# A change to a kernel

A Trainium2 kernel in raw Bass. Each change is traced through the code before it is run; then its result is given, and at the end why.

## The inputs

The reference program's inputs, by name, type and shape:

~~~text
r_items: int32 [2048]
r_users: int32 [2048]
r_history_users: int32 [2048, 100]
L0_rec_item_table: float32 [12500, 128]
L0_rec_user_table: float32 [62500, 128]
L0_rec_W1: float32 [384, 1024]
L0_rec_b1: float32 [1024]
L0_rec_g1: float32 [1024]
L0_rec_be1: float32 [1024]
L0_rec_a1: float32 [1]
L0_rec_W2: float32 [1024, 512]
L0_rec_b2: float32 [512]
L0_rec_g2: float32 [512]
L0_rec_be2: float32 [512]
L0_rec_a2: float32 [1]
L0_rec_W3: float32 [512, 1]
L0_rec_b3: float32 [1]
~~~

## The kernel

This version passes the check below. Parts that the changes do not touch are left out, as marked.

~~~python
import itertools
from contextlib import ExitStack
import concourse.bass as bass
from concourse import mybir
P = 128
F32 = mybir.dt.float32
I32 = mybir.dt.int32
ALU = mybir.AluOpType
ACT = mybir.ActivationFunctionType
AX_X = mybir.AxisListType.X
GROUP = 4
GROUPS = 4
RING = GROUP * GROUPS
MIN_SLOTS = 20
FIRST_SLOTS = RING + 4 * GROUP
TOP = 8
END_PARTS = ((0, 2), (2, 1))
OWN_SLOTS = 5
DICE_EPS = 0.001
BN_EPS = 1e-05
CHUNK = 256
FILLERS = (10, 8)
SIGNED = 6
def recommender_kernel(nc, items, users, history, item_table, user_table, W1, b1, g1, be1, a1,
                       W2, b2, g2, be2, a2, W3, b3, out):
    B, HIST = history.shape
    N_ITEM, D = item_table.shape
    N_USER = user_table.shape[0]
    D_IN, D1 = W1.shape
    D2 = W2.shape[1]
    TILES = B // P
    KX, M1, M2 = D_IN // P, D1 // P, D2 // P
    spans = [(0, P), (P, P)] + [(b, CHUNK) for b in range(CHUNK, B, CHUNK)]
    N_SPANS = len(spans)
    NARROW = 2
    DIRECT = 4
    QUARTER = 4 * P
    Z_DVE = 2
    FIRST = 2 * P
    Z_POOL = 1
    EARLY = 8
    LOW, HIGH = HIST // 2, HIST - MIN_SLOTS
    BINS = HIGH - LOW + 1
    LAST, LAST_ITEM = N_USER - 1, N_ITEM - 1
    SLOTS = TILES * HIST
    COLS = SLOTS + HIST + 2 * RING
    PAIRS = SLOTS // GROUP + TILES + 1
    assert D == P and D_IN == 3 * P and B % CHUNK == 0 and TILES * P == B
    assert CHUNK == 2 * P and N_USER % 2 == 0 and BINS * TILES <= 512 and 2 * TILES * TILES <= 512
    with ExitStack() as ctx:
        def sb(name, shape, dt=F32):
            return ctx.enter_context(nc.sbuf_tensor(name, shape, dt))
        def sem(name):
            return ctx.enter_context(nc.semaphore(name))
        h1 = sb("h1", [P, M1, B])
        w1 = sb("w1", [P, KX, D1])
# ... lines 57 to 59 left out
        WHOSE, OUT = HIST, HIST + 2
        ROW = HIST + 4
# ... lines 62 to 65 left out
        slot_no = wide[:, at:at + COLS]
# ... lines 67 to 82 left out
        raw = work[:, COLS:COLS + GROUP * PAIRS]
        score = work[:, COLS + GROUP * PAIRS:COLS + 2 * GROUP * PAIRS]
# ... lines 85 to 130 left out
        rows = sb("rows", [P, RING, D])
        dev_sq = rows.rearrange("p j d -> p (j d)")
        assert RING * D >= M1 * CHUNK
        prod = sb("prod", [P, GROUP, D])
# ... lines 135 to 145 left out
        both_T = sb("both_T", [P, 3 * P])
# ... lines 147 to 149 left out
        ones = sb("ones", [P, P])
# ... lines 151 to 155 left out
        over = sb("over", [P, 2])
        bias3 = sb("bias3", [P, 1])
        stats1 = sb("stats1", [P, M1, TILES, 6])
        stats2 = sb("stats2", [P, M2, N_SPANS - 1, 6])
        mv = sb("mv", [P, M1, 2])
        mv_end = sb("mv_end", [P, M1, 2])
        bn_v = sb("bn_v", [P, M1])
        bn_r = sb("bn_r", [P, M1])
        bn_m = sb("bn_m", [P, M1])
        scale1 = sb("scale1", [P, M1])
        shift1 = sb("shift1", [P, M1])
        scale2 = sb("scale2", [P, M2])
        shift2 = sb("shift2", [P, M2])
        col_sum = sb("col_sum", [P, CHUNK])
        sq_sum = sb("sq_sum", [P, CHUNK])
        var_eps = sb("var_eps", [P, 1])
        bn_eps = sb("bn_eps", [P, 1])
        stats3 = sb("stats3", [P, TILES, 6])
        mv3 = sb("mv3", [P, TILES, 2])
        var2 = sb("var2", [P, TILES])
        inv2 = sb("inv2", [P, TILES])
        guess = sb("guess", [P, TILES - EARLY])
        minus_arg = sb("minus_arg", [P, TILES])
        y_sum = sb("y_sum", [P, TILES])
        root_dry = sb("root_dry", [P, 1])
# ... lines 181 to 183 left out
        b1c, g1c, be1c = (par[:, i * M1:(i + 1) * M1] for i in range(3))
        b2c, g2c, be2c, w3c = (par[:, 3 * M1 + i * M2:3 * M1 + (i + 1) * M2] for i in range(4))
        ps = ctx.enter_context(nc.psum_tensor("ps", [P, 8, 512], F32))
# ... lines 187 to 203 left out
        filler_ps = ps[:, 7, 3 * P:4 * P]
        par_ps = ps[:, 2, 256:256 + n_par]
        pooled_ps = ps[:, 1, 0:P]
        quarter_ps = ps[:, 1, :].rearrange("p (q d) -> p q d", d=D)
        l1_ps = ps[:, 2:4, :].rearrange("p a (m b) -> p (a m) b", b=P)
        user_now = ps[:, 4, 0:D]
        turn_ps = ps[:, 5, 0:3 * P]
        l2_ps = [ps[:, 2 * i:2 * i + 2, :].rearrange("p a (m b) -> p (a m) b", b=CHUNK) for i in range(2)]
        idle_ps = ps[:, 0, 0:P]
        avg_ps = [ps[:, 4 + 3 * i, 0:CHUNK] for i in range(2)]
        inv_ps = [ps[:, 5, i * CHUNK:(i + 1) * CHUNK] for i in range(2)]
        var_ps = ps[:, 6, 0:CHUNK]
        counted_ps = [ps[:, i, :] for i in range(3)]
        turned_ps = [ps[:, 3 + i, :] for i in range(2)]
        y_ps = ps[:, 0, 0:TILES]
        weighted_ps = [ps[:, i, :] for i in (5, 6, 7, 1, 2)]
        RING_W = 5
# ... lines 221 to 237 left out
        dried = sem("dried")
# ... lines 239 to 265 left out
        arrived = sem("arrived")
# ... lines 267 to 273 left out
        multiplied = sem("multiplied")
        dotted = sem("dotted")
        scored = sem("scored")
        slot_scaled = sem("slot_scaled")
        rows_free = sem("rows_free")
        end_scaled = sem("end_scaled")
        end_multiplied = sem("end_multiplied")
        end_dotted = sem("end_dotted")
        end_scored = sem("end_scored")
        pair_summed = sem("pair_summed")
        pooled = sem("pooled")
        pooled_kept = sem("pooled_kept")
        l1_done = sem("l1_done")
        l1_kept = sem("l1_kept")
        stats_done = sem("stats_done")
        passed = sem("passed")
        aggregated = sem("aggregated")
        bn_rooted = [sem(f"bn_rooted{n}") for n in (1, 2)]
        bn_step = [sem(f"bn_step{n}") for n in (1, 2)]
# ... lines 293 to 334 left out
        N_CONSTS = 16
        IDS_FIXED_1, IDS_FIXED_2 = 6, 14
        BINS_READ = 29
        N_FIRST, N_IDENT = 2, 4
        def hold(eng, semaphore, value):
            if not isinstance(value, int) or value > 0:
                eng.wait_ge(semaphore, value)
        def hold_apart(eng, semaphore, value):
            hold(eng, semaphore, value)
            if not isinstance(value, int):
                eng.sem_inc(passed, 1)
        def end_of(eng, t):
            return eng.value_load(ends[0:1, t + 1:t + 2], min_val=MIN_SLOTS * (t + 1), max_val=HIST * (t + 1))
        def more_of(eng, i):
            return eng.value_load(more[0:1, i:i + 1], min_val=1, max_val=TILES - OWN_SLOTS)
        def chunk(c):
            return slice(spans[c][0], spans[c][0] + spans[c][1])
        def tiles_of(c):
            return range(spans[c][0] // P, (spans[c][0] + spans[c][1]) // P)
        def dev_of(c):
            return dev[c % 3][:, 0:M1 * spans[c][1]]
        def by_block(flat, m):
            return flat.rearrange("p (m b) -> p m b", m=m)
        def stats_of(c):
            return () if c == 0 else (0, slice(0, CHUNK)) if c == 1 else (c - 1, chunk(c))
        def by_other(c):
            return range(3, M1) if c == 0 else range(0, M1) if c in (2, 4) else range(5, M1) if c == 3 else range(M1 - 2, M1)
        def z_before(q):
            return 0 if q == 0 else 2 * (M2 - Z_DVE) if q == 1 else 2 * (M2 - Z_DVE) + M2 - Z_POOL + (q - 2) * M2
        def others(c):
            return sum(len(by_other(x)) for x in range(1, c + 1))
# ... lines 366 to 422 left out
            def set_flags(i):
                pool.wait_ge(prep, (IDS_FIXED_1, IDS_FIXED_2)[i])
                nc.gpsimd.tensor_scalar(people[:, :, OUT + i], ids_fix[:, i * TILES:(i + 1) * TILES], float((LAST, LAST_ITEM)[i]), None,
                                        ALU.is_equal).then_inc(flags_set, 1)
            def gather_own(i, of, idx):
                nc.gpsimd.indirect_dma_start(of, None, (user_table, item_table)[i],
                                             bass.IndirectOffsetOnAxis(idx, 0)).then_inc(own_landed[i], 16)
# ... lines 430 to 441 left out
            def gather(q, j):
                s = q * GROUP + j
                nc.gpsimd.indirect_dma_start(rows[:, s, :], None, user_table,
                                             bass.IndirectOffsetOnAxis(slot_idx[:, s:s + 1], 0)).then_inc(landed[s], 16)
            def relay(q, count):
                for j in range(GROUP):
                    pool.wait_ge(landed[q * GROUP + j], count)
                    pool.sem_inc(arrived, 1)
# ... lines 450 to 472 left out
            def normalise(c):
                for k in by_other(c):
                    nc.gpsimd.tensor_scalar(h1[:, k, chunk(c)], h1[:, k, chunk(c)], scale1[:, k:k + 1],
                                            shift1[:, k:k + 1], ALU.mult, ALU.add).then_inc(normed_other, 1)
# ... lines 477 to 528 left out
        def _(dve):
# ... lines 530 to 604 left out
            def find_places(t, j, of=slice(0, M1)):
                shape = [P, of.stop - of.start, P]
                nc.vector.scalar_tensor_tensor(places[:, of, j, :],
                                               rank.rearrange("p (m j) -> p m j", j=2)[:, of, j].unsqueeze(2).to_broadcast(shape),
                                               -float(t * P), col_no[:, 0:P].unsqueeze(1).to_broadcast(shape),
                                               ALU.add, ALU.is_equal).then_inc(places_found, 1)
            def find_own_places(i, t):
                shape = [P, OWN_SLOTS, P]
                nc.vector.scalar_tensor_tensor(own_places[i], own_rank[:, i, 0:OWN_SLOTS].unsqueeze(2).to_broadcast(shape),
                                               -float(t * P), col_no[:, 0:P].unsqueeze(1).to_broadcast(shape),
                                               ALU.add, ALU.is_equal).then_inc(own_places_found[i], 1)
                with dve.Fori(0, own_more[i]) as s:
                    hold(dve, more_used[i], own_more[i] * t + s + 1)
                    nc.vector.scalar_tensor_tensor(more_places[i][:, :], own_rank[:, i, bass.ds(s + OWN_SLOTS, 1)].to_broadcast([P, P]),
                                                   -float(t * P), col_no[:, 0:P],
                                                   ALU.add, ALU.is_equal).then_inc(more_found[i], 1)
# ... lines 621 to 631 left out
            def find_top(t, before):
                hold_apart(dve, keys_cut, before)
                nc.vector.max(top[:, :], ranked[:, t % 2, 0:HIST]).then_inc(top_found, 1)
            def hand_top(col, before):
                hold(dve, top_found, before + 1)
                nc.vector.tensor_scalar(stream[:, bass.ds(col, TOP)], top[:, :], -1.0, float(LAST), ALU.mult, ALU.add).then_inc(sorted_out, 1)
            def cut_top(t, before):
                hold_apart(dve, sorted_out, before + 1)
                of = ranked[:, t % 2, 0:HIST]
                nc.vector.match_replace(of, top[:, :], of, 0.0).then_inc(keys_cut, 1)
# ... lines 642 to 665 left out
            dve.wait_ge(prep, 42)
            nc.vector.tensor_tensor_scan(ends_f[:, 1:TILES + 1], ones[:, 0:TILES], slots[:, :], 0.0, ALU.mult, ALU.add).then_inc(prep, 1)
            dve.wait_ge(prep, 43)
            nc.vector.tensor_copy(ends[:, :], ends_f[:, :]).then_inc(plan_ready, 1)
            nc.vector.tensor_copy(tile_slots[:, :], slots[:, :]).then_inc(plan_ready, 1)
            dve.wait_ge(plan_ready, 2)
            def slots_of(t):
                return dve.value_load(tile_slots[0:1, t:t + 1], min_val=MIN_SLOTS, max_val=HIST)
            def rounds_of(slots):
                return (slots + (TOP - 1)) >> 3
# ... lines 676 to 696 left out
            def layer1_stats(t):
                dve.wait_ge(l1_kept, M1 * (t + 1))
                for m in range(M1):
                    nc.vector.bn_stats(stats1[:, m, t, :], h1[:, m, t * P:(t + 1) * P]).then_inc(stats_done, 1)
            def weigh(g, t, op, bound, feed=False, round_no=None):
                hold(dve, arrived, g * GROUP + GROUP)
                at = bass.ds((g & (GROUPS - 1)) * GROUP, GROUP)
# ... lines 704 to 709 left out
                hold(dve, multiplied, g + (t + 1))
                nc.vector.tensor_reduce(raw[:, pair], prod[:, :, :], AX_X, ALU.add).then_inc(dotted, 1)
                if round_no is not None:
                    hand_top(col, sorted_before[t] + round_no)
# ... lines 714 to 716 left out
                if round_no is not None:
                    cut_top(t + 1, sorted_before[t] + round_no)
                if feed:
                    nc.vector.tensor_copy(slot_idx[:, at], stream[:, bass.ds(g * GROUP + RING, GROUP)]).then_inc(idx_ready, 1)
            next_slots = slots_of(1)
            def weigh_end(g, t, bound):
                for i, (j, n) in enumerate(END_PARTS):
                    hold(dve, arrived, g * GROUP + (j + n))
                    part = bass.ds(g * GROUP + (t * GROUP + j), n)
                    nc.vector.tensor_tensor(prod[:, j:j + n, :], rows[:, bass.ds((g & (GROUPS - 1)) * GROUP + j, n), :],
                                            user_now.unsqueeze(1).to_broadcast([P, n, D]), ALU.mult).then_inc(end_multiplied, 1)
                    dve.wait_ge(end_multiplied, i + 1)
                    nc.vector.tensor_reduce(raw[:, part], prod[:, j:j + n, :], AX_X, ALU.add).then_inc(end_dotted, 1)
                    dve.wait_ge(end_dotted, i + 1)
                    nc.vector.scalar_tensor_tensor(score[:, part], slot_no[:, bass.ds(g * GROUP + j, n)], bound, raw[:, part],
                                                   ALU.is_lt, ALU.mult).then_inc(end_scored, 1)
            sorted_before = [first_rounds]
            for t in range(TILES):
                last = t + 1 == TILES
                if t:
                    begin.append(dve.snap(begin[t] + next_slots))
                if t and not last:
# ... lines 739 to 767 left out
                def group(r):
                    if isinstance(r, int) and not t:
                        return r
                    return (dve.snap(r + g0) if t else r).with_bounds(max_val=HIST * (t + 1) // GROUP - 1)
                from_begin = ends_f[:, t:t + 1]
                if last:
                    for i in range(GROUPS):
                        weigh(group(i), t, ALU.is_ge, from_begin, True)
                        if i in (1, 2):
                            dve.wait_ge(stats_done, M1 * (t - 1))
                            for m in range((i - 1) * 4, i * 4):
                                nc.vector.bn_aggr(mv[:, m, :], stats1[:, m, 0:t - 1, :].rearrange("p t s -> p (t s)")).then_inc(bn_step[0], 1)
                    layer1_stats(t - 1)
                    dve.wait_ge(stats_done, M1 * t)
                    means = stats1[:, :, t - 1, :].rearrange("p m (h s) -> p m h s", s=3)[:, :, :, 1]
                    nc.vector.tensor_tensor(means, means, b1c.unsqueeze(2).to_broadcast([P, M1, 2]), ALU.subtract).then_inc(bn_step[0], 1)
                    with dve.Fori(GROUPS, g1 - g0) as r:
                        weigh(group(r), t, ALU.is_ge, from_begin, True)
                elif t == 0:
                    rounds = rounds_of(next_slots)
                    sorted_before.append(sorted_before[t] + rounds)
# ... lines 789 to 820 left out
                    layer1_stats(t - 1)
                if t < TILES - 1:
                    weigh(g1, t, ALU.is_lt, ends_f[:, t + 1:t + 2])
                else:
                    weigh_end(g1, t, ends_f[:, t + 1:t + 2])
            for m in range(M1):
                if m % 4 == 0:
                    dve.wait_ge(l1_done, 2 * (TILES - 1) + m // 4 + 1)
                nc.vector.bn_stats(stats1[:, m, TILES - 1, :], l1_ps[:, m, :]).then_inc(stats_done, 1)
            for m in range(M1):
                dve.wait_ge(stats_done, M1 * (TILES - 1) + m + 1)
                nc.vector.bn_aggr(mv_end[:, m, :], stats1[:, m, TILES - 2:TILES, :].rearrange("p t s -> p (t s)")).then_inc(bn_step[0], 1)
            n = 2 * M1 + 1
            dve.wait_ge(bn_step[0], n)
            share = 2.0 / TILES
            nc.vector.tensor_tensor(mv_end[:, :, 0], mv_end[:, :, 0], b1c, ALU.add).then_inc(bn_step[0], 1)
            nc.vector.scalar_tensor_tensor(bn_v[:, :], mv[:, :, 1], float(TILES - 2) / 2, mv_end[:, :, 1], ALU.mult, ALU.add).then_inc(bn_step[0], 1)
            dve.wait_ge(bn_step[0], n + 1)
            nc.vector.tensor_tensor(bn_m[:, :], mv[:, :, 0], mv_end[:, :, 0], ALU.subtract).then_inc(bn_step[0], 1)
            dve.wait_ge(bn_step[0], n + 3)
            nc.vector.scalar_tensor_tensor(bn_r[:, :], bn_m[:, :], 1.0 - share, bn_m[:, :], ALU.mult, ALU.mult).then_inc(bn_step[0], 1)
            nc.vector.scalar_tensor_tensor(bn_m[:, :], bn_m[:, :], 1.0 - share, mv_end[:, :, 0], ALU.mult, ALU.add).then_inc(bn_step[0], 1)
            dve.wait_ge(bn_step[0], n + 4)
            nc.vector.tensor_tensor(bn_v[:, :], bn_v[:, :], bn_r[:, :], ALU.add).then_inc(aggregated, 1)
            dve.wait_ge(bn_rooted[0], 1)
            nc.vector.tensor_tensor(scale1[:, :], bn_r[:, :], g1c, ALU.mult).then_inc(bn_step[0], 1)
            dve.wait_ge(bn_step[0], n + 6)
            nc.vector.tensor_tensor(bn_m[:, :], bn_m[:, :], scale1[:, :], ALU.mult).then_inc(bn_step[0], 1)
            dve.wait_ge(bn_step[0], n + 7)
            nc.vector.tensor_tensor(shift1[:, :], be1c, bn_m[:, :], ALU.subtract).then_inc(bn_ready[0], 1)
            dve.wait_ge(l1_kept, M1 * TILES)
            dve.wait_ge(bn_ready[0], 1)
            for k in by_other(0):
                nc.vector.tensor_scalar(h1[:, k, chunk(0)], h1[:, k, chunk(0)], scale1[:, k:k + 1],
                                        shift1[:, k:k + 1], ALU.mult, ALU.add).then_inc(normed_first, 1)
            def center(c):
                w = spans[c][1]
                dve.wait_ge(avg_ready, c + 1)
                if c >= 3:
                    dve.wait_ge(dice_done, 2 * (c - 2))
                nc.vector.tensor_tensor(by_block(dev_of(c), M1), h1[:, :, chunk(c)],
                                        avg_ps[c % 2][:, 0:w].unsqueeze(1).to_broadcast([P, M1, w]),
                                        ALU.subtract).then_inc(dev_ready, 1)
            def halve_squares(c, first):
                w = spans[c][1]
                sq = by_block(dev_sq[:, 0:M1 * w], M1)
                if first:
                    dve.wait_ge(squared, c)
                    nc.vector.tensor_tensor(sq[:, 0:4, :], sq[:, 0:4, :], sq[:, 4:8, :], ALU.add).then_inc(sq_step, 1)
                else:
                    dve.wait_ge(sq_step, 2 * c - 1)
                    nc.vector.tensor_tensor(sq[:, 0:2, :], sq[:, 0:2, :], sq[:, 2:4, :], ALU.add).then_inc(sq_step, 1)
                    dve.wait_ge(sq_step, 2 * c)
                    dve.wait_ge(var_ready, c)
                    nc.vector.tensor_tensor(sq_sum[:, 0:w], sq[:, 0, :], sq[:, 1, :], ALU.add).then_inc(sq_summed, 1)
            def halve_blocks(c, first):
                w = spans[c][1]
                half = by_block(col_tree[:, 0:4 * w], 4)
                if first:
                    dve.wait_ge(normed_act, sum(M1 - len(by_other(x)) for x in range(c + 1)))
                    dve.wait_ge(normed_other, others(c))
                    if c > DIRECT:
                        dve.wait_ge(col_summed, c - DIRECT)
                    nc.vector.tensor_tensor(half, h1[:, 0:4, chunk(c)], h1[:, 4:8, chunk(c)], ALU.add).then_inc(col_step, 1)
                else:
                    dve.wait_ge(col_step, 2 * (c - DIRECT) + 1)
# ... lines 887 to 890 left out
                    nc.vector.tensor_tensor(col_sum[:, 0:w], half[:, 0, :], half[:, 1, :], ALU.add).then_inc(col_summed, 1)
            def scale(c):
                w = spans[c][1]
                dve.wait_ge(rooted, c + 1)
                m = M1 if c else M1 // 2
                for k in range(0, M1, m):
                    of = by_block(dev_of(c), M1)[:, k:k + m, :]
                    nc.vector.tensor_tensor(of, of, inv_ps[c % 2][:, 0:w].unsqueeze(1).to_broadcast([P, m, w]),
                                            ALU.mult).then_inc(arg_ready, 1)
            def mix(c):
                if c == 0:
                    dve.wait_ge(par_ready, 6)
                for half in (slice(0, 4), slice(4, M1)):
                    dve.wait_ge(gated, c + 2 if c else half.stop // 4)
                    nc.vector.scalar_tensor_tensor(h1[:, half, chunk(c)], by_block(dev_of(c), M1)[:, half, :], over[:, 0:1],
                                                   h1[:, half, chunk(c)], ALU.add, ALU.mult).then_inc(dice_done, 1)
            def count_chunk(c):
                at, users_at = stats_of(c)
                dve.wait_ge(l2_kept, M2 * (c + 1))
                for k in range(M2):
                    nc.vector.bn_stats(stats2[:, k, at, :], h2[:, k, users_at]).then_inc(l2_stats_done, 1)
# ... lines 912 to 954 left out
            def count(t):
                dve.wait_ge(z_for_count, t + 1)
                nc.vector.bn_stats(stats3[:, t, :], counted_ps[t % 3]).then_inc(z_counted, 1)
            def aggregate(t):
                dve.wait_ge(z_counted, t + 1)
                nc.vector.bn_aggr(mv3[:, t, :], stats3[:, t, :]).then_inc(bn_step[1], 1)
            def spread(of):
                dve.wait_ge(bn_step[1], M2 + 2 + of.stop)
                nc.vector.tensor_scalar(var2[:, of], mv3[:, of, 1], float(D2), D2 * DICE_EPS,
                                        ALU.mult, ALU.add).then_inc(var2_ready, 1)
            def make_args(of):
                nc.vector.scalar_tensor_tensor(minus_arg[:, of], mv3[:, of, 0], -1.0, inv2[:, of],
                                               ALU.mult, ALU.mult).then_inc(arg2_ready, 1)
            def sum_up(t):
                dve.wait_ge(gated2, t + 1)
                dve.wait_ge(z_weighted, t + 1)
                nc.vector.scalar_tensor_tensor(gate[:, t, :], gate[:, t, :], over[:, 1:2], weighted_ps[t % RING_W],
                                               ALU.add, ALU.mult, accum_out=y_sum[:, t:t + 1]).then_inc(y_summed, 1)
# ... lines 973 to 997 left out
        def _(act):
            for moved in own_moved:
                act.sem_inc(moved, 1)
            act.wait_ge(consts_made, N_CONSTS)
            nc.scalar.activation(root_dry[:, :], ones[:, 0:1], ACT.Sign).then_inc(dried, 1)
            halves = [slice(i * (n_idx // 2), (i + 1) * (n_idx // 2)) for i in range(2)]
            for i, half in enumerate(halves):
                act.wait_ge(hist_loaded[i], 16)
                nc.scalar.activation(hist_sign[i], hist_raw[:, half], ACT.Sign, scale=2.0,
                                     bias=ones[:, 0:1]).then_inc(signs_made, 1)
            act.wait_ge(hist_fixed, 1)
            for t in range(SIGNED):
                of = slice(t * HIST, (t + 1) * HIST)
                nc.scalar.activation(is_last[:, of], hist_fix[:, of], ACT.Sign, scale=-1.0, bias=edge_no[:, 0:1],
                                     accum_out=sign_sum[:, t:t + 1]).then_inc(signs_summed, 1)
            for i, half in enumerate(halves):
                act.wait_ge(hist_fixed, i + 1)
                nc.scalar.activation(hist_low[:, half], hist_fix[:, half], ACT.Relu, scale=-1.0,
                                     bias=half_no[:, 0:1]).then_inc(keys_low, 1)
            for i, half in enumerate(halves):
                act.wait_ge(keys_low, i + 1)
                nc.scalar.activation(people[:, i * M1:(i + 1) * M1, 0:HIST],
                                     hist_low[:, half].rearrange("p (t h) -> p t h", h=HIST), ACT.Relu, scale=-1.0,
                                     bias=last_no[:, 0:1]).then_inc(keys_fixed, 1)
            def keep_rows(t):
                act.wait_ge(rows_placed, t + 1)
                if t >= 2:
                    act.wait_ge(user_kept, t - 1)
                    act.wait_ge(item_set, t - 1)
                nc.scalar.activation(ranked[:, t % 2, :], rows_ps, ACT.Copy).then_inc(tile_kept, 1)
                nc.scalar.activation(whose[:, t, :], rows_ps[:, WHOSE:WHOSE + 2], ACT.Copy).then_inc(whose_kept, 1)
            keep_rows(0)
            act.wait_ge(most_ready, 1)
            for i in range(2):
                with act.Fori(0, more_of(act, i)) as s:
                    hold(act, own_landed[i], s * 16 + (OWN_SLOTS + 1) * 16)
                    nc.scalar.activation(own_rows[i][:, bass.ds(s + OWN_SLOTS, 1), :], next_row[:, i, :], ACT.Copy).then_inc(own_moved[i], 1)
            act.wait_ge(last_loaded, 32)
            act.wait_ge(plan_ready, 1)
            begin = [0]
            def keep_layer1(t, first):
                act.wait_ge(l1_done, 2 * t + first // 4 + 1)
                if t == TILES - 1:
                    act.wait_ge(stats_done, M1 * t + first + 4)
                for m in range(first, first + 4):
                    nc.scalar.activation(h1[:, m, t * P:(t + 1) * P], l1_ps[:, m, :], ACT.Identity,
                                         bias=b1c[:, m:m + 1]).then_inc(l1_kept, 1)
            rows_flat = rows.rearrange("p s d -> p (s d)")
            def scale_rows(g, t):
                if not isinstance(g, int):
                    g = act.snap(g).with_bounds(max_val=HIST * (t + 1) // GROUP - 1)
                hold(act, scored, g + (t + 1))
                hold(act, pair_summed, g + (GROUPS if t == TILES - 1 else 1))
                at = (g & (GROUPS - 1)) * (GROUP * D)
                pair = g * GROUP + t * GROUP
                if not isinstance(g, int):
                    at, pair = act.snap(at), act.snap(pair)
                for j in range(GROUP):
                    to = end_rows[:, j, :] if t == TILES - 1 else scaled[:, bass.ds(at + j * D, D)]
                    sc = nc.scalar.activation(to, rows_flat[:, bass.ds(at + j * D, D)], ACT.Copy,
                                              scale=score[:, bass.ds(pair + j, 1)])
                sc.then_inc(rows_free, 1)
            def scale_end(g, t):
                last = t == TILES - 1
                g = act.snap(g).with_bounds(max_val=HIST * (t + 1) // GROUP - 1)
                if last:
                    hold(act, pair_summed, g + GROUPS)
                else:
                    hold(act, scored, g + (t + 1))
                at, pair = act.snap((g & (GROUPS - 1)) * (GROUP * D)), act.snap(g * GROUP + t * GROUP)
                for j in range(sum(n for _, n in END_PARTS) if last else GROUP):
                    if last:
                        act.wait_ge(end_scored, END_PARTS.index(max(part for part in END_PARTS if part[0] <= j)) + 1)
                    sc = nc.scalar.activation(end_rows[:, j, :], rows_flat[:, bass.ds(at + j * D, D)], ACT.Copy,
                                              scale=score[:, bass.ds(pair + j, 1)])
                    if last or j == GROUP - 1:
                        sc.then_inc(slot_scaled if last else end_scaled, 1)
            for t in range(TILES):
                begin.append(end_of(act, t))
                g0, g1 = begin[t] >> 2 if t else 0, begin[t + 1] >> 2
                act.wait_ge(last_weighed, t + 1)
                if t:
                    act.wait_ge(pooled, t)
                nc.scalar.activation(last_scaled[:, :], last_row[:, :], ACT.Copy,
                                     scale=last_weight[:, 0:1]).then_inc(last_ready, 1)
                for i in range(GROUPS):
                    scale_rows(g0 + i, t)
                    if i == 0:
                        act.wait_ge(turned, t + 1)
                        n = 3 * P if t else 2 * P
                        nc.scalar.activation(both_T[:, 0:n], turn_ps[:, 0:n], ACT.Copy).then_inc(both_kept, 1)
                    elif t and i < 3:
                        keep_layer1(t - 1, 4 * i - 4)
                    elif i == 1:
                        keep_rows(1)
                with act.Fori(g0 + GROUPS, g1) as g:
                    scale_rows(g, t)
                if t + 2 < TILES:
                    keep_rows(t + 2)
                scale_end(g1, t)
                if t == 0:
                    act.wait_ge(par_ready, 2)
                act.wait_ge(pooled, t + 1)
                if t < TILES - 1:
                    nc.scalar.activation(quarters[:, :, :], quarter_ps, ACT.Copy).then_inc(pooled_kept, 1)
                else:
                    nc.scalar.activation(pooled_T[:, :], pooled_ps, ACT.Copy).then_inc(pooled_kept, 1)
            act.wait_ge(dried, 1)
            nc.scalar.activation(root_dry[:, :], ones[:, 0:1], ACT.Abs_reciprocal_sqrt)
            keep_layer1(TILES - 1, 0)
            keep_layer1(TILES - 1, 4)
            act.wait_ge(aggregated, 1)
            act.wait_ge(slot_no_made, 4)
            nc.scalar.activation(bn_r[:, :], bn_v[:, :], ACT.Abs_reciprocal_sqrt, bias=bn_eps[:, 0:1], scale=2.0 / TILES).then_inc(bn_rooted[0], 1)
            act.wait_ge(bn_ready[0], 1)
            def normalise(c):
                for k in range(M1):
                    if k not in by_other(c):
                        nc.scalar.activation(h1[:, k, chunk(c)], h1[:, k, chunk(c)], ACT.Identity,
                                             bias=shift1[:, k:k + 1], scale=scale1[:, k:k + 1]).then_inc(normed_act, 1)
            def take_root(c):
                w = spans[c][1]
                act.wait_ge(var_ready, c + 1)
                if c >= 2:
                    act.wait_ge(arg_ready, c)
                nc.scalar.activation(inv_ps[c % 2][:, 0:w], var_ps[:, 0:w], ACT.Abs_reciprocal_sqrt,
                                     bias=var_eps[:, 0:1]).then_inc(rooted, 1)
            def square(c):
                if c > 1:
# ... lines 1127 to 1138 left out
            def open_gate(c):
                n = M1 * spans[c][1] // (1 if c else 2)
                for k in range(1 if c else 2):
                    act.wait_ge(arg_ready, c + 2 if c else k + 1)
                    of = dev_of(c)[:, k * n:(k + 1) * n]
                    nc.scalar.activation(of, of, ACT.Sigmoid).then_inc(gated, 1)
            def keep_layer2(c):
                w = spans[c][1]
                for k in range(M2):
                    act.wait_ge(l2_done, 2 * c + k // 2 + 1)
                    nc.scalar.activation(h2[:, k, chunk(c)], l2_ps[c % 2][:, k, 0:w], ACT.Identity,
                                         bias=b2c[:, k:k + 1], scale=rest[:, 0:1]).then_inc(l2_kept, 1)
            normalise(0)
            normalise(1)
# ... lines 1153 to 1175 left out
            def normalise_z(k, of):
                nc.scalar.activation(h2[:, k, of], h2[:, k, of], ACT.Identity, bias=shift2[:, k:k + 1],
                                     scale=scale2[:, k:k + 1]).then_inc(z_normed, 1)
# ... lines 1179 to 1194 left out
        def _(pe):
# ... lines 1196 to 1202 left out
            def warm_up(count):
                for _ in range(count):
                    nc.tensor.matmul(filler_ps, ident[:, :], not_before[:, :], start=True, stop=True)
# ... lines 1206 to 1212 left out
            def place_keys(t, j):
# ... lines 1214 to 1223 left out
                if j == 1:
                    mm.then_inc(rows_placed, 1)
            def place_own(i, t):
                pe.wait_ge(own_places_found[i], t + 1)
# ... lines 1228 to 1232 left out
                of = own_ps[:, i * D:(i + 1) * D]
                def first(s):
                    return nc.tensor.matmul(of, own_places[i][:, s, :], own_rows[i][:, s, :], start=(i == 0 and s == 0),
                                            stop=(i == 1 and s == OWN_SLOTS - 1), skip_group_check=True)
                first(0)
                with pe.Fori(0, own_more[i]) as s:
                    hold(pe, more_found[i], own_more[i] * t + s + 1)
                    nc.tensor.matmul(of, more_places[i][:, :], own_rows[i][:, bass.ds(s + OWN_SLOTS, 1), :], start=False, stop=False,
                                     skip_group_check=True).then_inc(more_used[i], 1)
                for s in range(1, OWN_SLOTS):
                    mm = first(s)
                mm.then_inc(own_placed[i], 1)
            for used in more_used:
                pe.sem_inc(used, 1)
# ... lines 1247 to 1259 left out
            def keep_busy(count):
                for _ in range(count):
                    nc.tensor.matmul(idle_ps, ident[:, :], ident[:, :], start=True, stop=True)
            def layer1_own(t, blocks):
                if blocks.start == 0:
                    pe.wait_ge(both_kept, t + 1)
                if t:
                    pe.wait_ge(l1_kept, M1 * (t - 1) + blocks.stop)
                for m in blocks:
                    for k, of in ((0, P), (2, 0)):
                        nc.tensor.matmul(l1_ps[:, m, :], w1[:, k, m * P:(m + 1) * P], both_T[:, of:of + P],
                                         start=(k == 0 and m == blocks.start), stop=False, skip_group_check=True)
            def layer1_pooled(t):
                if t == TILES - 1:
                    pe.wait_ge(pooled_kept, t + 1)
                else:
                    pe.wait_ge(both_kept, t + 2)
                for m in range(M1):
                    mm = nc.tensor.matmul(l1_ps[:, m, :], w1[:, 1, m * P:(m + 1) * P],
                                          pooled_T[:, :] if t == TILES - 1 else both_T[:, 2 * P:3 * P],
                                          start=False, stop=True, skip_group_check=True)
                    if m % 4 == 3:
                        mm.then_inc(l1_done, 1)
            def add_rows(g, t, first=False):
                if not isinstance(g, int):
                    g = pe.snap(g).with_bounds(max_val=HIST * (t + 1) // GROUP - 1)
                at = (g & (GROUPS - 1)) * (GROUP * D)
                if not isinstance(g, int) and t < TILES - 1:
                    at = pe.snap(at)
                hold(pe, rows_free, g + 1)
                if t == TILES - 1:
                    for j in range(GROUP):
                        mm = nc.tensor.matmul(pooled_ps, end_rows[:, j, :], ident[:, :], start=(first and j == 0), stop=False,
                                              skip_group_check=True)
                else:
                    mm = nc.tensor.matmul(ps[:, 1, :], ident[:, :], scaled[:, bass.ds(at, GROUP * D)], start=first, stop=False,
                                          skip_group_check=True)
                mm.then_inc(pair_summed, 1)
            def add_end(t):
                if t == TILES - 1:
                    for j in range(sum(n for _, n in END_PARTS)):
                        pe.wait_ge(slot_scaled, j + 1)
                        mm = nc.tensor.matmul(pooled_ps, end_rows[:, j, :], ident[:, :], start=False, stop=False,
                                              skip_group_check=True)
                else:
                    pe.wait_ge(end_scaled, t + 1)
                    mm = nc.tensor.matmul(quarter_ps, ident[:, :], end_rows[:, :, :], start=False, stop=False,
                                          skip_group_check=True)
                mm.then_inc(pooled, 1)
            for t in range(TILES):
                begin.append(end_of(pe, t))
# ... lines 1311 to 1359 left out
            def product(c, o):
                w = spans[c][1]
                if o == 0 and c >= 2:
                    pe.wait_ge(l2_kept, M2 * (c - 1))
                for k in range(M1):
                    if o == 0 and k % 4 == 0:
                        pe.wait_ge(dice_done, 2 * c + k // 4 + 1)
                    mm = nc.tensor.matmul(l2_ps[c % 2][:, o, 0:w], w2[:, k, o * P:(o + 1) * P], h1[:, k, chunk(c)],
                                          start=(k == 0), stop=(k == M1 - 1))
                if o % 2:
                    mm.then_inc(l2_done, 1)
# ... lines 1371 to 1383 left out
            def average_sum(c):
                pe.wait_ge(dev_ready, c - 1)
                pe.wait_ge(col_summed, c - DIRECT + 1)
                nc.tensor.matmul(avg_ps[c % 2][:, 0:spans[c][1]], mean_of1[:, :], col_sum[:, 0:spans[c][1]],
                                 start=True, stop=True).then_inc(avg_ready, 1)
# ... lines 1389 to 1437 left out
            def turn(t):
                if t >= 2:
                    pe.wait_ge(gated2, t - 1)
                for k in range(M2):
                    mm = nc.tensor.transpose(turned_ps[t % 2][:, k * P:(k + 1) * P], h2[:, k, t * P:(t + 1) * P], ident[:, :])
                mm.then_inc(z_turned, 1)
            def turn_weighted(t):
                pe.wait_ge(zw_pool, M2 * (t * P // QUARTER + 1))
                if t >= RING_W:
                    pe.wait_ge(y_summed, t - RING_W + 1)
                elif t >= 3:
                    pe.wait_ge(z_counted, max(u for u in range(TILES) if u % 3 == t - 2) + 1)
                for k in range(M2):
                    mm = nc.tensor.transpose(weighted_ps[t % RING_W][:, k * P:(k + 1) * P], zw[:, k, t * P:(t + 1) * P], ident[:, :])
                mm.then_inc(z_weighted, 1)
            def move_home(t):
                if t < TILES - 1:
                    pe.wait_ge(y_moved, t + 1)
                else:
                    pe.wait_ge(last_moved, 1)
                mm = nc.tensor.matmul(y_ps, back[:, t, :], y_placed[:, t, :], start=(t == 0), stop=(t == TILES - 1),
                                      skip_group_check=True)
                if t == TILES - 1:
                    mm.then_inc(y_home, 1)
# ... lines 1462 to 1482 left out
_INS = ['r_items', 'r_users', 'r_history_users', 'L0_rec_item_table', 'L0_rec_user_table', 'L0_rec_W1', 'L0_rec_b1',
        'L0_rec_g1', 'L0_rec_be1', 'L0_rec_a1', 'L0_rec_W2', 'L0_rec_b2', 'L0_rec_g2', 'L0_rec_be2', 'L0_rec_a2',
        'L0_rec_W3', 'L0_rec_b3']
_OUTS = [((2048, 1), 'float32')]
def kernel(**inputs):
# ... lines 1488 to 1493 left out
    for name in _INS:
        a = _np.ascontiguousarray(inputs[name])
        arrays[f"in_{name}_dram"] = a
        args.append(nc.dram_tensor(f"in_{name}_dram", a.shape, _mybir.dt.from_np(a.dtype), kind="ExternalInput").ap())
    for i, (shape, dtype) in enumerate(_OUTS):
        dt = _mybir.dt.from_np(_np.dtype(dtype))
        args.append(nc.dram_tensor(f"out_{i}_dram", shape, dt, kind="ExternalOutput").ap())
# ... lines 1501 to 1505 left out
~~~

## The check

Each version is built for the chip and then run in the instruction-level simulator with its race detector on. The run must end, and the outputs must be finite and agree with the reference within bounds. A version can fail by a data race, a semaphore race, a deadlock, NaN or inf, wrong values, a read of memory that it has not written, or a refusal by the build. The simulator fills memory that was never written with NaN and refuses most reads of bytes that still belong to an earlier tile. The race detector takes semaphore waits and drains, with what follows from them, as order. Queue order serves between TensorE's matmuls and transposes, except in the row-tile case below; on another engine it does not order a compute instruction's write after an earlier compute instruction's read, whatever the distance. It also counts as data races, when nothing orders them, two engines on one PSUM bank and 32-partition quadrant, reads included; two matmuls from different row tiles of one tiling mode into one bank and quadrant; and two Pool instructions in which different Q7 cores both read or both write the same 16 partitions, the cores being counted from each operand's start partition. A wait on an engine's compute instruction covers its earlier compute instructions. Most reads of SBUF or PSUM bytes last written under another tensor's name are refused, padding included.

## Change 1, to the kernel above

~~~diff
--- before.py
+++ after.py
@@ -14,7 +14,7 @@
 MIN_SLOTS = 20
 FIRST_SLOTS = RING + 4 * GROUP
 TOP = 8
-END_PARTS = ((0, 2), (2, 1))
+END_SLOTS = GROUP - 1
 OWN_SLOTS = 5
 DICE_EPS = 0.001
 BN_EPS = 1e-05
@@ -159,7 +159,6 @@
         stats2 = sb("stats2", [P, M2, N_SPANS - 1, 6])
         mv = sb("mv", [P, M1, 2])
         mv_end = sb("mv_end", [P, M1, 2])
-        bn_v = sb("bn_v", [P, M1])
         bn_r = sb("bn_r", [P, M1])
         bn_m = sb("bn_m", [P, M1])
         scale1 = sb("scale1", [P, M1])
@@ -169,6 +168,8 @@
         col_sum = sb("col_sum", [P, CHUNK])
         sq_sum = sb("sq_sum", [P, CHUNK])
         var_eps = sb("var_eps", [P, 1])
+        end_live = sb("end_live", [P, END_SLOTS])
+        end_score = sb("end_score", [P, END_SLOTS])
         bn_eps = sb("bn_eps", [P, 1])
         stats3 = sb("stats3", [P, TILES, 6])
         mv3 = sb("mv3", [P, TILES, 2])
@@ -209,7 +210,10 @@
         user_now = ps[:, 4, 0:D]
         turn_ps = ps[:, 5, 0:3 * P]
         l2_ps = [ps[:, 2 * i:2 * i + 2, :].rearrange("p a (m b) -> p (a m) b", b=CHUNK) for i in range(2)]
-        idle_ps = ps[:, 0, 0:P]
+        idle_ps = filler_ps
+        last_l1_ps = [ps[:, (2, 5, 3, 0)[m // 2], (m % 2) * P:(m % 2 + 1) * P] for m in range(M1)]
+        def l1_of(t, m):
+            return last_l1_ps[m] if t == TILES - 1 else l1_ps[:, m, :]
         avg_ps = [ps[:, 4 + 3 * i, 0:CHUNK] for i in range(2)]
         inv_ps = [ps[:, 5, i * CHUNK:(i + 1) * CHUNK] for i in range(2)]
         var_ps = ps[:, 6, 0:CHUNK]
@@ -277,8 +281,7 @@
         slot_scaled = sem("slot_scaled")
         rows_free = sem("rows_free")
         end_scaled = sem("end_scaled")
-        end_multiplied = sem("end_multiplied")
-        end_dotted = sem("end_dotted")
+        end_marked = sem("end_marked")
         end_scored = sem("end_scored")
         pair_summed = sem("pair_summed")
         pooled = sem("pooled")
@@ -720,16 +723,14 @@
                     nc.vector.tensor_copy(slot_idx[:, at], stream[:, bass.ds(g * GROUP + RING, GROUP)]).then_inc(idx_ready, 1)
             next_slots = slots_of(1)
             def weigh_end(g, t, bound):
-                for i, (j, n) in enumerate(END_PARTS):
-                    hold(dve, arrived, g * GROUP + (j + n))
-                    part = bass.ds(g * GROUP + (t * GROUP + j), n)
-                    nc.vector.tensor_tensor(prod[:, j:j + n, :], rows[:, bass.ds((g & (GROUPS - 1)) * GROUP + j, n), :],
-                                            user_now.unsqueeze(1).to_broadcast([P, n, D]), ALU.mult).then_inc(end_multiplied, 1)
-                    dve.wait_ge(end_multiplied, i + 1)
-                    nc.vector.tensor_reduce(raw[:, part], prod[:, j:j + n, :], AX_X, ALU.add).then_inc(end_dotted, 1)
-                    dve.wait_ge(end_dotted, i + 1)
-                    nc.vector.scalar_tensor_tensor(score[:, part], slot_no[:, bass.ds(g * GROUP + j, n)], bound, raw[:, part],
-                                                   ALU.is_lt, ALU.mult).then_inc(end_scored, 1)
+                nc.vector.tensor_scalar(end_live[:, :], slot_no[:, bass.ds(g * GROUP, END_SLOTS)], bound, None,
+                                        ALU.is_lt).then_inc(end_marked, 1)
+                dve.wait_ge(end_marked, 1)
+                for j in range(END_SLOTS):
+                    hold_apart(dve, arrived, g * GROUP + (j + 1))
+                    nc.vector.scalar_tensor_tensor(prod[:, j, :], rows[:, bass.ds((g & (GROUPS - 1)) * GROUP + j, 1), :].squeeze(1),
+                                                   end_live[:, j:j + 1], user_now, ALU.mult, ALU.mult,
+                                                   accum_out=end_score[:, j:j + 1]).then_inc(end_scored, 1)
             sorted_before = [first_rounds]
             for t in range(TILES):
                 last = t + 1 == TILES
@@ -779,6 +780,10 @@
                                 nc.vector.bn_aggr(mv[:, m, :], stats1[:, m, 0:t - 1, :].rearrange("p t s -> p (t s)")).then_inc(bn_step[0], 1)
                     layer1_stats(t - 1)
                     dve.wait_ge(stats_done, M1 * t)
+                    dve.wait_ge(bn_step[0], M1)
+                    nc.vector.memset(stats1[:, :, t - 2, 3], float((TILES - 2) * P)).then_inc(bn_step[0], 1)
+                    nc.vector.tensor_tensor(stats1[:, :, t - 2, 4], mv[:, :, 0], b1c, ALU.subtract).then_inc(bn_step[0], 1)
+                    nc.vector.tensor_scalar(stats1[:, :, t - 2, 5], mv[:, :, 1], float((TILES - 2) * P), None, ALU.mult).then_inc(bn_step[0], 1)
                     means = stats1[:, :, t - 1, :].rearrange("p m (h s) -> p m h s", s=3)[:, :, :, 1]
                     nc.vector.tensor_tensor(means, means, b1c.unsqueeze(2).to_broadcast([P, M1, 2]), ALU.subtract).then_inc(bn_step[0], 1)
                     with dve.Fori(GROUPS, g1 - g0) as r:
@@ -824,29 +829,24 @@
                 else:
                     weigh_end(g1, t, ends_f[:, t + 1:t + 2])
             for m in range(M1):
-                if m % 4 == 0:
-                    dve.wait_ge(l1_done, 2 * (TILES - 1) + m // 4 + 1)
-                nc.vector.bn_stats(stats1[:, m, TILES - 1, :], l1_ps[:, m, :]).then_inc(stats_done, 1)
+                if m % 2 == 0:
+                    dve.wait_ge(l1_done, 2 * (TILES - 1) + m // 2 + 1)
+                nc.vector.bn_stats(stats1[:, m, TILES - 1, :], l1_of(TILES - 1, m)).then_inc(stats_done, 1)
+            n = M1 + 4
+            dve.wait_ge(bn_step[0], n)
+            joined = stats1.rearrange("p m t s -> p m (t s)")[:, :, (TILES - 3) * 6 + 3:TILES * 6]
             for m in range(M1):
                 dve.wait_ge(stats_done, M1 * (TILES - 1) + m + 1)
-                nc.vector.bn_aggr(mv_end[:, m, :], stats1[:, m, TILES - 2:TILES, :].rearrange("p t s -> p (t s)")).then_inc(bn_step[0], 1)
-            n = 2 * M1 + 1
-            dve.wait_ge(bn_step[0], n)
-            share = 2.0 / TILES
-            nc.vector.tensor_tensor(mv_end[:, :, 0], mv_end[:, :, 0], b1c, ALU.add).then_inc(bn_step[0], 1)
-            nc.vector.scalar_tensor_tensor(bn_v[:, :], mv[:, :, 1], float(TILES - 2) / 2, mv_end[:, :, 1], ALU.mult, ALU.add).then_inc(bn_step[0], 1)
+                nc.vector.bn_aggr(mv_end[:, m, :], joined[:, m, :]).then_inc(aggregated, 1)
+            dve.wait_ge(aggregated, M1)
+            nc.vector.tensor_tensor(bn_m[:, :], mv_end[:, :, 0], b1c, ALU.add).then_inc(bn_step[0], 1)
             dve.wait_ge(bn_step[0], n + 1)
-            nc.vector.tensor_tensor(bn_m[:, :], mv[:, :, 0], mv_end[:, :, 0], ALU.subtract).then_inc(bn_step[0], 1)
-            dve.wait_ge(bn_step[0], n + 3)
-            nc.vector.scalar_tensor_tensor(bn_r[:, :], bn_m[:, :], 1.0 - share, bn_m[:, :], ALU.mult, ALU.mult).then_inc(bn_step[0], 1)
-            nc.vector.scalar_tensor_tensor(bn_m[:, :], bn_m[:, :], 1.0 - share, mv_end[:, :, 0], ALU.mult, ALU.add).then_inc(bn_step[0], 1)
+            nc.vector.tensor_tensor(bn_m[:, :], bn_m[:, :], g1c, ALU.mult).then_inc(bn_step[0], 1)
+            dve.wait_ge(bn_rooted[0], 1)
+            dve.wait_ge(bn_step[0], n + 2)
+            nc.vector.tensor_tensor(bn_m[:, :], bn_m[:, :], bn_r[:, :], ALU.mult).then_inc(bn_step[0], 1)
+            nc.vector.tensor_tensor(scale1[:, :], bn_r[:, :], g1c, ALU.mult).then_inc(bn_step[0], 1)
             dve.wait_ge(bn_step[0], n + 4)
-            nc.vector.tensor_tensor(bn_v[:, :], bn_v[:, :], bn_r[:, :], ALU.add).then_inc(aggregated, 1)
-            dve.wait_ge(bn_rooted[0], 1)
-            nc.vector.tensor_tensor(scale1[:, :], bn_r[:, :], g1c, ALU.mult).then_inc(bn_step[0], 1)
-            dve.wait_ge(bn_step[0], n + 6)
-            nc.vector.tensor_tensor(bn_m[:, :], bn_m[:, :], scale1[:, :], ALU.mult).then_inc(bn_step[0], 1)
-            dve.wait_ge(bn_step[0], n + 7)
             nc.vector.tensor_tensor(shift1[:, :], be1c, bn_m[:, :], ALU.subtract).then_inc(bn_ready[0], 1)
             dve.wait_ge(l1_kept, M1 * TILES)
             dve.wait_ge(bn_ready[0], 1)
@@ -1036,11 +1036,12 @@
             act.wait_ge(plan_ready, 1)
             begin = [0]
             def keep_layer1(t, first):
-                act.wait_ge(l1_done, 2 * t + first // 4 + 1)
-                if t == TILES - 1:
-                    act.wait_ge(stats_done, M1 * t + first + 4)
+                if t < TILES - 1:
+                    act.wait_ge(l1_done, 2 * t + first // 4 + 1)
                 for m in range(first, first + 4):
-                    nc.scalar.activation(h1[:, m, t * P:(t + 1) * P], l1_ps[:, m, :], ACT.Identity,
+                    if t == TILES - 1 and m % 2 == 0:
+                        act.wait_ge(stats_done, M1 * t + m + 2)
+                    nc.scalar.activation(h1[:, m, t * P:(t + 1) * P], l1_of(t, m), ACT.Identity,
                                          bias=b1c[:, m:m + 1]).then_inc(l1_kept, 1)
             rows_flat = rows.rearrange("p s d -> p (s d)")
             def scale_rows(g, t):
@@ -1065,11 +1066,11 @@
                 else:
                     hold(act, scored, g + (t + 1))
                 at, pair = act.snap((g & (GROUPS - 1)) * (GROUP * D)), act.snap(g * GROUP + t * GROUP)
-                for j in range(sum(n for _, n in END_PARTS) if last else GROUP):
+                for j in range(END_SLOTS if last else GROUP):
                     if last:
-                        act.wait_ge(end_scored, END_PARTS.index(max(part for part in END_PARTS if part[0] <= j)) + 1)
+                        act.wait_ge(end_scored, j + 1)
                     sc = nc.scalar.activation(end_rows[:, j, :], rows_flat[:, bass.ds(at + j * D, D)], ACT.Copy,
-                                              scale=score[:, bass.ds(pair + j, 1)])
+                                              scale=end_score[:, j:j + 1] if last else score[:, bass.ds(pair + j, 1)])
                     if last or j == GROUP - 1:
                         sc.then_inc(slot_scaled if last else end_scaled, 1)
             for t in range(TILES):
@@ -1094,6 +1095,9 @@
                     scale_rows(g, t)
                 if t + 2 < TILES:
                     keep_rows(t + 2)
+                if t == TILES - 1:
+                    act.wait_ge(dried, 1)
+                    nc.scalar.activation(root_dry[:, :], ones[:, 0:1], ACT.Abs_reciprocal_sqrt)
                 scale_end(g1, t)
                 if t == 0:
                     act.wait_ge(par_ready, 2)
@@ -1102,13 +1106,11 @@
                     nc.scalar.activation(quarters[:, :, :], quarter_ps, ACT.Copy).then_inc(pooled_kept, 1)
                 else:
                     nc.scalar.activation(pooled_T[:, :], pooled_ps, ACT.Copy).then_inc(pooled_kept, 1)
-            act.wait_ge(dried, 1)
-            nc.scalar.activation(root_dry[:, :], ones[:, 0:1], ACT.Abs_reciprocal_sqrt)
             keep_layer1(TILES - 1, 0)
             keep_layer1(TILES - 1, 4)
-            act.wait_ge(aggregated, 1)
+            act.wait_ge(aggregated, M1)
             act.wait_ge(slot_no_made, 4)
-            nc.scalar.activation(bn_r[:, :], bn_v[:, :], ACT.Abs_reciprocal_sqrt, bias=bn_eps[:, 0:1], scale=2.0 / TILES).then_inc(bn_rooted[0], 1)
+            nc.scalar.activation(bn_r[:, :], mv_end[:, :, 1], ACT.Abs_reciprocal_sqrt, bias=bn_eps[:, 0:1]).then_inc(bn_rooted[0], 1)
             act.wait_ge(bn_ready[0], 1)
             def normalise(c):
                 for k in range(M1):
@@ -1267,18 +1269,18 @@
                     pe.wait_ge(l1_kept, M1 * (t - 1) + blocks.stop)
                 for m in blocks:
                     for k, of in ((0, P), (2, 0)):
-                        nc.tensor.matmul(l1_ps[:, m, :], w1[:, k, m * P:(m + 1) * P], both_T[:, of:of + P],
-                                         start=(k == 0 and m == blocks.start), stop=False, skip_group_check=True)
+                        nc.tensor.matmul(l1_of(t, m), w1[:, k, m * P:(m + 1) * P], both_T[:, of:of + P],
+                                         start=(k == 0 and (m == blocks.start or t == TILES - 1 and m % 2 == 0)), stop=False, skip_group_check=True)
             def layer1_pooled(t):
                 if t == TILES - 1:
                     pe.wait_ge(pooled_kept, t + 1)
                 else:
                     pe.wait_ge(both_kept, t + 2)
                 for m in range(M1):
-                    mm = nc.tensor.matmul(l1_ps[:, m, :], w1[:, 1, m * P:(m + 1) * P],
+                    mm = nc.tensor.matmul(l1_of(t, m), w1[:, 1, m * P:(m + 1) * P],
                                           pooled_T[:, :] if t == TILES - 1 else both_T[:, 2 * P:3 * P],
                                           start=False, stop=True, skip_group_check=True)
-                    if m % 4 == 3:
+                    if m % 4 == 3 or (t == TILES - 1 and m % 2):
                         mm.then_inc(l1_done, 1)
             def add_rows(g, t, first=False):
                 if not isinstance(g, int):
@@ -1297,7 +1299,7 @@
                 mm.then_inc(pair_summed, 1)
             def add_end(t):
                 if t == TILES - 1:
-                    for j in range(sum(n for _, n in END_PARTS)):
+                    for j in range(END_SLOTS):
                         pe.wait_ge(slot_scaled, j + 1)
                         mm = nc.tensor.matmul(pooled_ps, end_rows[:, j, :], ident[:, :], start=False, stop=False,
                                               skip_group_check=True)
~~~

### Trace

1. Diff inventory.
- Constants: `END_PARTS` becomes `END_SLOTS` = 3.
- SBUF: `bn_v` [P,8] goes; `end_live` and `end_score` [P,3] come.
- PSUM: `idle_ps` moves from bank 0 to `filler_ps` (bank 7, columns 384-511). `last_l1_ps` puts the last tile's eight blocks in banks 2, 5, 3, 0, two per bank.
- Semaphores: `end_multiplied` and `end_dotted` go; `end_marked` comes.
- `weigh_end`: one mask, then three fused multiply-accumulates.
- Last tile on DVE: three writes into `stats1[:, :, t - 2, 3..5]`, `joined` aggregation, new counts of `bn_step[0]`, and `aggregated` rising to M1.
- ACT: `keep_layer1` waits, `scale_end` scale operand, earlier `root_dry`, root from `mv_end`.
- PE: start flags, `l1_done` increments, `add_end` loop.

2. Sizes. B = 2048 gives TILES = 16. `h1[:, 4:8]` and the halving give M1 = 8. Removed bytes per partition are 32 and added bytes are 24, alignment apart.

3. `weigh_end`, t = 15. Does the first write to `prod` meet the previous `tensor_reduce` still reading it? The mask increments `end_marked`, and `dve.wait_ge(end_marked, 1)` covers that instruction and its predecessors on DVE. This closes the reuse of `prod` and the read of `end_live`. `weigh_end` is called once, so the literal 1 is right.

4. Arrival. Waits are g*4+1, +2, +3; the old waits were +2 and +3. `relay` increments `arrived` once per landed slot in order, so j's row has landed. The maximum is unchanged. `hold_apart` adds only `passed` increments, as in `find_top`.

5. Operands. `rows` is SBUF [P,1,D] squeezed to [P,D], `end_live[:, j:j+1]` is a pointer scalar, and `user_now` is the only PSUM input. The Trainium skill's VectorE and PSUM pages allow one PSUM tensor input, and all operands start at partition 0. `accum_out` has the form of `sum_up`, which also uses it with no seed. The value is sum(row * live * user), equal to the old dot times mask.

6. Consumer. ACT waits `end_scored` j+1 and reads `end_score[:, j:j + 1]`; DVE writes other columns meanwhile. The three increments meet waits 1, 2, 3. `slot_scaled` rises three times, and `add_end` waits 1, 2, 3. The old `score` columns have no remaining reader in `scale_end` for the last tile.

7. `stats1` overwrite. At t = 15, `mv` comes from tiles 0..13, eight `bn_aggr`. Tile 13's words 3..5 are then overwritten. Can an aggregation still be reading them? `dve.wait_ge(bn_step[0], M1)` waits for all eight, which also makes `mv` readable. The earlier `bn_stats` writes are behind the `stats_done` wait of 112.

8. `joined` is columns 13*6+3 = 81 to 96, so 15 words, five triples: the merged triple, two of tile 14, two of tile 15. Counts are 1792+128+128 = 2048. Are the means on one footing? Tiles 0..13 and 14 were measured on `h1` with b1 and both have `b1c` subtracted; tile 15 is read from PSUM without b1. `bn_m` adds `b1c` back. Word 5 is variance times 1792, the count-weighted form. Whether `bn_aggr` takes an odd number of triples, the Trainium skill does not say; the code treats three words as one record in `rearrange("p m (h s) -> ...", s=3)`.

9. `bn_step[0]` totals: 8 + 3 + 1 = 12 = M1+4 = n. The aggregations wait 12. `bn_m` add gives 13 = n+1, the g1 multiply 14 = n+2, the bn_r multiply 15, `scale1` 16 = n+4. Each wait is reachable, and each dependent read follows its wait. shift = be1 - mean*g*r, correct. `scale1` reaches ACT through n+4 before `bn_ready[0]`.

10. Root. ACT waits `aggregated` 8, all `mv_end` writes. Variance is the full one, so scale 2/TILES rightly goes. A possible later use of `aggregated` or `bn_v` would lie in left-out lines; printed `spread` counts `bn_step[1]` separately. `root_dry` still waits `dried`, so its second write is ordered.

11. Layer 1 start flags. For t = 15, m = 0, 2, 4, 6 with k = 0 start, one per bank. m = 1 finds bits cleared by m = 0's start and overwrites; its k = 2 matmul adds. The Trainium skill's PSUM page says a start clears the whole bank, so the start must precede the partner's first write: m = 0 precedes m = 1, and so on. `layer1_pooled` then adds with start False.

12. Bank availability. Bank 2 (m 0,1): `l1_kept` 116 for blocks ending at 4. Bank 3 (m 4,5): 120 for blocks ending at 8. Bank 5 held `turn_ps`; `both_kept` 16 says ACT's copy of the last turn finished. For bank 0, if it held rows earlier, ACT's `keep_rows(15)` runs at t = 13, before `both_kept` 16, so it is covered. The placement of `rows_ps` is left out, as are the call sites of `layer1_own`.

13. `l1_done`: tiles 0..14 give 30; the last gives increments at m = 1, 3, 5, 7. DVE waits 31, 32, 33, 34 at m = 0, 2, 4, 6. PE is then writing a different bank from the one DVE reads. ACT waits `stats_done` 120+m+2: 122, 124, 126, 128, so DVE has left each bank before ACT reads it. No bank has two engines.

14. Later reuse. `product(0)` writes bank 0 only after `dice_done`, which descends from all `l1_kept`. `inv_ps` in bank 5 is written after `var_ready`, which also descends from all `l1_kept`. Both close.

15. `idle_ps` in bank 7. Bank 0 would now disturb m = 6, 7, so it had to leave there. Bank 7 also holds `avg_ps[1]`, read by DVE in `center(1)`. Does `keep_busy` run between `average(1)` and that read? If it did, PE and DVE would share a bank and quadrant. The calls are in left-out lines, so the question stays open. Calls made before the averages would be clean.

16. Weighing. Every printed count and order closes. The riskiest printed new access is DVE's read of blocks spread over banks 2, 5, 3, 0, closed by `dve.wait_ge(l1_done, 2 * (TILES - 1) + m // 2 + 1)` and ACT's per-pair `stats_done` wait. What remains is the unseen placement of `keep_busy` against `avg_ps[1]`, a possible bank race. The forecast is a pass, with a data race as the main alternative.

Verdict before the run: it passes the check (chance of passing: 69 in 100).

### Result

The version passed the check. It also gave the right result on a Trainium2 chip.

## Why change 1 passed

A near version failed with a data race:

~~~text
PsumBankConflict: PSUM bank conflict (core 0): DVE READ(ps) and the earlier PE WRITE(ps) both use PSUM bank 2, partitions 0-31, and nothing orders them: the earlier instruction is PE instruction #1103 and engine DVE is only synchronized with PE instructions through #1101.
Prior Instruction I-18180 :  PE Matmult out=[dt.float32@ps_set+1408:[[4096, 128], [1, 128]]] in=[dt.float32@pooled_T_set:[[128, 128], [1, 128]], dt.float32@w1_set+1408:[[3072, 128], [1, 128]]] start_tensor_calc=False stop_tensor_calc=True tile_size=(128, 128) tile_position=(0, 0)  update:S[l1_done]++1
[cut]
~~~

From that version to this one:

~~~diff
--- before.py
+++ after.py
@@ -211,5 +211,8 @@
         turn_ps = ps[:, 5, 0:3 * P]
         l2_ps = [ps[:, 2 * i:2 * i + 2, :].rearrange("p a (m b) -> p (a m) b", b=CHUNK) for i in range(2)]
-        idle_ps = ps[:, 0, 0:P]
+        idle_ps = filler_ps
+        last_l1_ps = [ps[:, (2, 5, 3, 0)[m // 2], (m % 2) * P:(m % 2 + 1) * P] for m in range(M1)]
+        def l1_of(t, m):
+            return last_l1_ps[m] if t == TILES - 1 else l1_ps[:, m, :]
         avg_ps = [ps[:, 4 + 3 * i, 0:CHUNK] for i in range(2)]
         inv_ps = [ps[:, 5, i * CHUNK:(i + 1) * CHUNK] for i in range(2)]
@@ -829,5 +832,5 @@
                 if m % 2 == 0:
                     dve.wait_ge(l1_done, 2 * (TILES - 1) + m // 2 + 1)
-                nc.vector.bn_stats(stats1[:, m, TILES - 1, :], l1_ps[:, m, :]).then_inc(stats_done, 1)
+                nc.vector.bn_stats(stats1[:, m, TILES - 1, :], l1_of(TILES - 1, m)).then_inc(stats_done, 1)
             n = M1 + 4
             dve.wait_ge(bn_step[0], n)
@@ -1038,6 +1041,6 @@
                 for m in range(first, first + 4):
                     if t == TILES - 1 and m % 2 == 0:
-                        act.wait_ge(l1_done, 2 * t + m // 2 + 1)
-                    nc.scalar.activation(h1[:, m, t * P:(t + 1) * P], l1_ps[:, m, :], ACT.Identity,
+                        act.wait_ge(stats_done, M1 * t + m + 2)
+                    nc.scalar.activation(h1[:, m, t * P:(t + 1) * P], l1_of(t, m), ACT.Identity,
                                          bias=b1c[:, m:m + 1]).then_inc(l1_kept, 1)
             rows_flat = rows.rearrange("p s d -> p (s d)")
@@ -1267,6 +1270,6 @@
                 for m in blocks:
                     for k, of in ((0, P), (2, 0)):
-                        nc.tensor.matmul(l1_ps[:, m, :], w1[:, k, m * P:(m + 1) * P], both_T[:, of:of + P],
-                                         start=(k == 0 and m == blocks.start), stop=False, skip_group_check=True)
+                        nc.tensor.matmul(l1_of(t, m), w1[:, k, m * P:(m + 1) * P], both_T[:, of:of + P],
+                                         start=(k == 0 and (m == blocks.start or t == TILES - 1 and m % 2 == 0)), stop=False, skip_group_check=True)
             def layer1_pooled(t):
                 if t == TILES - 1:
@@ -1275,5 +1278,5 @@
                     pe.wait_ge(both_kept, t + 2)
                 for m in range(M1):
-                    mm = nc.tensor.matmul(l1_ps[:, m, :], w1[:, 1, m * P:(m + 1) * P],
+                    mm = nc.tensor.matmul(l1_of(t, m), w1[:, 1, m * P:(m + 1) * P],
                                           pooled_T[:, :] if t == TILES - 1 else both_T[:, 2 * P:3 * P],
                                           start=False, stop=True, skip_group_check=True)
~~~

The easiest place to break is the last tile's read of layer-1 sums while PE is still adding. The near version kept all eight blocks in `l1_ps`, four to a bank, yet DVE waited `2 * (TILES - 1) + m // 2 + 1`, that is 31 after blocks 0 and 1.

In the message, `ps_set+1408` is bank 2, column 384, and `w1_set+1408` is k = 1, column 384: both are block m = 3. DVE was synchronized only through PE #1101, while #1103 still wrote the same bank. The read is most likely `bn_stats` of m = 0 or 1, since the message does not print the DVE instruction.

`last_l1_ps` cures this with banks `(2, 5, 3, 0)[m // 2]`, so each pair that a `l1_done` step covers owns a bank. ACT now waits `stats_done, M1 * t + m + 2`, which keeps it behind DVE in that bank and, through DVE, behind PE. The extra starts at m = 2 and 6 are needed because those banks are new to the group; m = 0 and 4 start as before.

The rule, from the check and the message and matched by the Trainium skill's PSUM page, is that two engines on one bank and quadrant need an order, even at different columns.

The trace in hindsight. Step 13 decided it: waits 31, 32, 33, 34 and 122, 124, 126, 128 recount correctly, one pair to a bank. Step 11's four starts also recount correctly. 

The result settles three doubts for this version: `bn_aggr` accepts the five triples of step 8; the placement of `keep_busy` against `avg_ps[1]` in step 15 brought no reported conflict; and the earlier users of banks 0 and 5 in step 12 are ordered. Steps 10, 12 and 15 rested partly on left-out lines. The correct chip result is reported separately from the simulator pass. The near version on a chip: not run.

To carry over. When a semaphore is made to release PSUM blocks in smaller groups, check that the blocks still being written by PE lie in other banks than the released ones, and that each newly used bank gets its own start matmul first.
